# A change to a kernel

A Trainium2 kernel in Tile. Each change is traced through the code before it is run; then its result is given, and at the end why.

## The kernel

This version passes the check below. Parts that the changes do not touch are left out, as marked.

~~~python
from contextlib import ExitStack
import concourse.bass as bass
import concourse.tile as tile
from concourse import mybir
from concourse.masks import make_identity
from concourse._compat import with_exitstack
F32 = mybir.dt.float32
F16 = mybir.dt.float16
BF16 = mybir.dt.bfloat16
I32 = mybir.dt.int32
AF = mybir.ActivationFunctionType
ALU = mybir.AluOpType
AX = mybir.AxisListType
PSUM = bass.MemoryType.PSUM
DVE = mybir.EngineType.DVE
SP = mybir.EngineType.SP
N = 1250
P = 125
NC = 10
D = 512
KD = D // 128
E = 40000
EJ = E // P
WIN = 32
NW = -(-N // WIN)
GE = 256
GT = GE // 128
NG = E // GE + NW
CG = 128 // WIN
NS = -(-NG // CG)
# ... lines 31 to 38 left out
BC = 2
NB = NC // BC
BN = BC * P
# ... lines 42 to 53 left out
    return bass.AP(tensor=ap.tensor, offset=ap.offset, ap=[[0, rows], [1, n]])
def spread(eng, out, in_):
    n = out.shape[0]
    m = n - n % 16
    for rows in (slice(0, m), slice(m, n)):
        eng.dma_start(out[rows], in_[rows])
# ... lines 60 to 63 left out
        self.ident = const.tile([128, 128], F32, name="ident")
# ... lines 65 to 71 left out
    def transpose(self, out, in_):
        rows = in_.shape[0]
        self.nc.tensor.transpose(out, in_, self.ident[:rows, :rows])
    def ln_stats(self, pool, chunks, n, name):
        nc = self.nc
        mv = pool.tile([P, n, 2], F32, name=f"{name}_mv")
# ... lines 78 to 92 left out
    def rsqrt(self, pool, out, v, name):
        nc = self.nc
        n = v.shape[1]
        r = pool.tile([P, n], F32, name=f"{name}_r", bufs=2)
        nc.scalar.activation(r, v, AF.Ln, bias=self.eps[:P])
        nc.scalar.activation(r, r, AF.Exp, scale=-0.5)
        t = pool.tile([P, n], F32, name=f"{name}_t", bufs=2)
        nc.vector.tensor_tensor(t, r, r, op=ALU.mult)
        nc.vector.scalar_tensor_tensor(t, v, LN_EPS, t, op0=ALU.add, op1=ALU.mult)
        nc.vector.tensor_scalar(t, t, -0.5, 1.5, op0=ALU.mult, op1=ALU.add)
        nc.vector.tensor_tensor(out, r, t, op=ALU.mult)
    def ln_apply(self, dst, src, mv, r, i):
        self.nc.vector.tensor_scalar(dst, src, mv[:, i, 0:1], r[:, i:i + 1],
                                     op0=ALU.subtract, op1=ALU.mult)
def sort_edges(k, src, dst, attr4, attr8, sorted_d, first, then):
# ... lines 108 to 115 left out
    with ExitStack() as es:
        sp = es.enter_context(tc.tile_pool(name="sort", bufs=1, reuse_waits="tile"))
        ps = es.enter_context(tc.tile_pool(name="sort_ps", bufs=1, reuse_waits="tile", space=PSUM))
# ... lines 119 to 140 left out
        nc.gpsimd.iota(near, pattern=[[-2 * WIN, NW]], base=1, channel_multiplier=0,
                       allow_small_or_imprecise_dtypes=True)
# ... lines 143 to 170 left out
        pt = ps.tile([128, NW + 1], F32, name="pt")
        nc.tensor.matmul(pt, ones, tot, start=True, stop=True)
# ... lines 173 to 192 left out
        upto = sp.tile([128, NW], F32, name="upto")
        nc.vector.tensor_tensor_scan(upto, ones_c, ng, 0.0, op0=ALU.mult, op1=ALU.add)
# ... lines 195 to 199 left out
        nc.vector.tensor_scalar(q, q, float(NS0), None, op0=ALU.max)
        si = sp.tile([NS, 1], F32, name="si")
        nc.gpsimd.iota(si, pattern=[[0, 1]], base=0, channel_multiplier=1,
                       allow_small_or_imprecise_dtypes=True)
        ji = sp.tile([NS, CG], F32, name="ji")
        nc.gpsimd.iota(ji, pattern=[[1, CG]], base=0, channel_multiplier=0,
                       allow_small_or_imprecise_dtypes=True)
        pi = sp.tile([128, 1], F32, name="pi")
        nc.gpsimd.iota(pi, pattern=[[0, 1]], base=0, channel_multiplier=1,
                       allow_small_or_imprecise_dtypes=True)
# ... lines 210 to 218 left out
        nc.vector.scalar_tensor_tensor(g, none, float(E), g, op0=ALU.mult, op1=ALU.add)
# ... lines 220 to 222 left out
        for of, to in (("g1", "win1"), ("g", "win")):
# ... lines 224 to 235 left out
        nc.vector.tensor_reduce(gone, part, axis=AX.X, op=ALU.add)
# ... lines 237 to 240 left out
        on = cols[:, 2, :]
        nc.vector.tensor_tensor(on, win, v["win1"], op=ALU.is_equal)
        nc.vector.tensor_scalar(on, on, end, None, op0=ALU.mult)
# ... lines 244 to 249 left out
        nc.vector.tensor_tensor(tmp, on, none, op=ALU.max)
# ... lines 251 to 256 left out
            same = sp.tile([NS, CG], F32, name="same")
# ... lines 258 to 282 left out
        ident = k.ident[:NS, :NS]
        def columns(t):
            return t[:, :, None].to_broadcast([NS, CG, WIN])
        wide = sp.tile([NS, 6, CG, WIN], F32, name="wide")
        for i, t in enumerate((on, to, back[:, 0, :], back[:, 1, :], back[:, 2, :], held)):
            nc.vector.tensor_copy(wide[:, i], columns(t))
        wide = wide.rearrange("s i j n -> s i (j n)")
# ... lines 290 to 326 left out
            before = sp.tile([P, P], F32, name="before")
            nc.vector.tensor_scalar(before, dif, 0.0, None, op0=ALU.is_gt)
            pre = ps.tile([P, NW], F32, name="pre")
# ... lines 330 to 347 left out
def up_projection(k, es, x, w, xup_d):
    tc, nc = k.tc, k.nc
    up = es.enter_context(tc.tile_pool(name="up", bufs=1, reuse_waits="tile"))
    ps = es.enter_context(tc.tile_pool(name="up_ps", bufs=2, reuse_waits="tile", space=PSUM))
    words = SW - D
    at = (NC - 1) * P // 4 * 4 + 4
# ... lines 354 to 361 left out
        row = diag[:, i, at + i - c * P:][:, :4 * words]
# ... lines 363 to 370 left out
        pt = ps.tile([128, 4, 128], F32, name="pt")
# ... lines 372 to 376 left out
        po = ps.tile([P, 4, 128], F32, name="po")
# ... lines 378 to 382 left out
def edge_sums(k, tables, sorted_d, xup_d, Ws, sums_d, zero, side):
# ... lines 384 to 392 left out
    with ExitStack() as es:
        cp = es.enter_context(tc.tile_pool(name="e_const", bufs=1, reuse_waits="tile"))
        ep = es.enter_context(tc.tile_pool(name="edges", bufs=2, reuse_waits="tile"))
        ps_a = es.enter_context(tc.tile_pool(name="e_psa", bufs=1, reuse_waits="tile", space=PSUM))
        ps_w = es.enter_context(tc.tile_pool(name="e_psw", bufs=2, reuse_waits="tile", space=PSUM))
        ps_m = es.enter_context(tc.tile_pool(name="e_psm", bufs=1, reuse_waits="tile", space=PSUM))
# ... lines 399 to 415 left out
        row = cp.tile([128, WIN], F32, name="row")
        nc.gpsimd.iota(row, pattern=[[1, WIN]], base=0, channel_multiplier=0,
                       allow_small_or_imprecise_dtypes=True)
        pa = ps_a.tile([128, 8, 128], F32, name="pa")
        pc = ps_a.tile([128, 3 * 512], F32, name="pc")
        pab = pa.rearrange("p (a b) d -> p a b d", a=2)
        pays, idxs, rows, hots, nets, made, outs = {}, {}, {}, {}, {}, {}, {}
# ... lines 423 to 430 left out
            idxs[s] = ep.tile([128, TT], I32, name="idx", bufs=3)
# ... lines 432 to 501 left out
        def sums(s, t, lo=-1, hi=3):
            oh = hots[s][1]
            ms = [made[s, t, j // 2][:, j % 2] for j in range(CG)]
            first, last = s == t == 0, t == GT - 1
# ... lines 506 to 536 left out
        def store(s):
            st = nc.gpsimd.indirect_dma_start(
# ... lines 539 to 657 left out
def out_projection(k, pool, ps, w, x, sums_d, c):
# ... lines 659 to 662 left out
    at = pool.tile([128, 8, P], F32, name="at", bufs=2)
    for h in range(2):
        pt = ps.tile([128, 4, 128], F32, name="pt", bufs=3)
# ... lines 666 to 668 left out
    po = ps.tile([P, 4, 128], F32, name="po", bufs=1)
# ... lines 670 to 677 left out
def adjacency(k, pool, ps, n, sums_d, nb_d, adjT_d, b):
# ... lines 679 to 689 left out
    for r in range(0, NC, 2):
        pt = ps.tile([128, 4, 128], F32, name="pt", bufs=n)[:P].rearrange("p (j i) n -> p j i n", j=2)
# ... lines 692 to 699 left out
def grouped_moe(k, x, sums_d, nb_d, adjT_d, finish, zs_d, W_out0, W_out1, ln_g, ln_b, wg_group, wg_inner,
                W1, b1, W2, b2, gln_g, gln_b):
    tc, nc = k.tc, k.nc
    G, EX, H = 4, 8, 256
    GX = G * EX
    HC = H // 128
    SL, TS, NT = MOE_SL, MOE_TS, MOE_NT
    HS = SL // 2
# ... lines 708 to 710 left out
    with ExitStack() as es:
        mp = es.enter_context(tc.tile_pool(name="moe", bufs=1, reuse_waits="tile"))
# ... lines 713 to 728 left out
        wp = sw.enter_context(tc.tile_pool(name="moe_w", bufs=6, reuse_waits="tile"))
# ... lines 730 to 736 left out
        with ExitStack() as s1:
            tc.keep_in_program_order(nc.scalar.preload_act_table_set("natural_log_exp_and_others"))
            tp = s1.enter_context(tc.tile_pool(name="moe_t", bufs=1, reuse_waits="tile"))
            ps = s1.enter_context(tc.tile_pool(name="moe_ps1", bufs=2, reuse_waits="tile", space=PSUM))
            w_out = out_weights(k, tp, W_out0, W_out1)
            wg = tp.tile([128, KD, G + GX], F32, name="wg")
# ... lines 743 to 755 left out
            pb = ps.tile([128, GX * HC + 2 * KD], F32, name="pl")
# ... lines 757 to 761 left out
            pb = ps.tile([P, GX], F32, name="pl")
# ... lines 763 to 770 left out
            nc.gpsimd.iota(dif, pattern=[[1, P]], base=0, channel_multiplier=-1,
                           allow_small_or_imprecise_dtypes=True)
            before = tp.tile([P, P], F32, name="before")
# ... lines 774 to 777 left out
            nc.gpsimd.iota(ti, pattern=[[0, 1]], base=0, channel_multiplier=1,
                           allow_small_or_imprecise_dtypes=True)
            ei = tp.tile([P, GX], F32, name="ei")
            nc.gpsimd.iota(ei, pattern=[[SL, GX]], base=0, channel_multiplier=0,
                           allow_small_or_imprecise_dtypes=True)
            lim = tp.tile([P, GX], F32, name="lim")
            nc.gpsimd.iota(lim, pattern=[[SL, GX]], base=SL, channel_multiplier=0,
                           allow_small_or_imprecise_dtypes=True)
            rev = tp.tile([P, EX], F32, name="rev")
            nc.gpsimd.iota(rev, pattern=[[-1, EX]], base=EX, channel_multiplier=0,
                           allow_small_or_imprecise_dtypes=True)
# ... lines 789 to 812 left out
            for blk in range(NB):
                cs = slice(blk * BC, (blk + 1) * BC)
                mv = tp.tile([P, BC, 2], F32, name="mv", bufs=2)
                for i in range(BC):
                    c = blk * BC + i
                    out_projection(k, tp, ps, w_out, x, sums_d, c)
                    st = tp.tile([P, 6], F32, name="st", bufs=4)
# ... lines 820 to 830 left out
                for i in range(BC):
# ... lines 832 to 837 left out
                    nT = tp.tile([128, KD, P], F32, name="nT", bufs=2)
                    nc.scalar.copy(nT, pn[:, :, :P])
                    pl = ps.tile([P, G + GX], F32, name="pl")
# ... lines 841 to 863 left out
                pr = ps.tile([P, BC * GX], F32, name="pl")
# ... lines 865 to 867 left out
                wide = [P, BC, GX]
# ... lines 869 to 877 left out
                for i in range(BC):
                    for j in range(4):
                        st = nc.gpsimd.indirect_dma_start(
# ... lines 881 to 887 left out
                if blk == 1:
                    pre = [load(e) for e in range(6)]
            pc = ps.tile([P, GX], F32, name="pl")
            nc.tensor.matmul(pc, ones, run[:, NC, :], start=True, stop=True)
            more = tp.tile([P, GX], F32, name="more")
# ... lines 893 to 900 left out
            upto = tp.tile([P, GX], F32, name="upto")
# ... lines 902 to 911 left out
            pt = ps.tile([1, NT], F32, name="pl")
# ... lines 913 to 915 left out
            wide = [P, NC, GX]
# ... lines 917 to 951 left out
        with ExitStack() as s2:
            sp = s2.enter_context(tc.tile_pool(name="moe_s", bufs=3, reuse_waits="tile"))
            ps_z = s2.enter_context(tc.tile_pool(name="moe_psz", bufs=1, reuse_waits="tile", space=PSUM))
            ps_h = s2.enter_context(tc.tile_pool(name="moe_psh", bufs=2, reuse_waits="tile", space=PSUM))
            ps_o = s2.enter_context(tc.tile_pool(name="moe_pso", bufs=3, reuse_waits="tile", space=PSUM))
            ps_j = s2.enter_context(tc.tile_pool(name="moe_psj", bufs=1, reuse_waits="tile", space=PSUM))
            def rows(e):
# ... lines 959 to 969 left out
            def expert(turned, w1, w2, bias, halves, n, between, store):
# ... lines 971 to 981 left out
                for j in range(halves):
                    po = ps_o.tile([128, D], F32, name="po")
# ... lines 984 to 1004 left out
            with tc.If(some > 0):
                for c in range(NC):
                    for j in range(4):
                        st = nc.gpsimd.indirect_dma_start(
                            out=zs_d, out_offset=bass.IndirectOffsetOnAxis(ap=over_slot[:, c, j:j + 1],
                                                                          axis=0),
# ... lines 1011 to 1020 left out
                    b = sp.tile([128, HC], F32, name="b1")
# ... lines 1022 to 1027 left out
        with ExitStack() as s3:
            cp = s3.enter_context(tc.tile_pool(name="moe_c", bufs=2, reuse_waits="tile"))
            ps = s3.enter_context(tc.tile_pool(name="moe_ps3", bufs=1, reuse_waits="tile", space=PSUM))
            g, x1_d = finish()
            xT = g.xT
            ys, mTs, pms, pgs, ms, stats, xns, pts, phs, arows = {}, {}, {}, {}, {}, {}, {}, {}, {}, {}
# ... lines 1034 to 1040 left out
                pts[c] = ps.tile([128, 4, 128], F32, name="pt", bufs=2)
# ... lines 1042 to 1053 left out
            def gain(c):
                pgs[c] = [ps.tile([P, D], F32, name=f"pg{a}") for a in range(2)]
# ... lines 1056 to 1092 left out
            def gained(c):
                pg = pgs.pop(c)
# ... lines 1095 to 1097 left out
            def final(c):
                st = stats[c + 2]
# ... lines 1100 to 1104 left out
            def normed(c):
                st = stats[c + 2]
# ... lines 1107 to 1110 left out
                pts[-1 - c] = ps.tile([128, 4, 128], F32, name="pt", bufs=2)
# ... lines 1112 to 1127 left out
                stats[t] = cp.tile([P, 3, 4], F32, name="st", bufs=3)
# ... lines 1129 to 1170 left out
class Gat:
    def __init__(self, k, stack, xT, W, watts, a_d):
        tc, nc = k.tc, k.nc
        self.k, self.xT, self.watts, self.a_d, self.layer = k, xT, watts, a_d, 0
        pool = stack.enter_context(tc.tile_pool(name="gat", bufs=1, reuse_waits="tile", side="right"))
        self.wp = stack.enter_context(tc.tile_pool(name="gat_w", bufs=8, reuse_waits="tile", side="right"))
# ... lines 1177 to 1181 left out
    def load_w(self, W):
        kin, cols = W.shape[0] // 128, W.shape[1] // 512
        w = [[self.wp.tile([128, 512], F32, name="w") for _ in range(kin)] for _ in range(cols)]
# ... lines 1185 to 1188 left out
    def terms(self, pool, ps, tag, lo, hi):
        nc, layer = self.k.nc, self.layer
        n, kin = (hi - lo) * P, self.watts[layer].shape[1]
        pa = ps.tile([128, 4, 128], F32, name=tag, bufs=2).rearrange("p a b -> p (a b)")
        cs = slice(lo * P, hi * P)
        for i in range(kin):
            nc.tensor.matmul(pa[:8, :n], self.watts[layer][:, i, :], self.xT[:, i, cs], start=i == 0,
                             stop=i == kin - 1)
        row = pool.tile([8, 4 * P], F32, name="arow", bufs=2)
        nc.scalar.copy(row[:, :n], pa[:8, :n])
        nc.sync.dma_start(self.a_d[:, cs], row[:, :n])
        return row
    def columns(self, row, ps, tag, lo, hi):
        pa = ps.tile([128, 4, 128], F32, name=tag, bufs=2)
        for c in range(hi - lo):
            self.k.transpose(pa[:P, c, :8], row[:, c * P:(c + 1) * P])
        self.k.nc.scalar.copy(self.acol[:, lo:hi, :], pa[:P, :hi - lo, :8])
    def product(self, ps, tag, bufs, kin, half, c):
        ph = ps.tile([P, 512], F32, name=tag, bufs=bufs)
        for i in range(kin):
            self.k.nc.tensor.matmul(ph, self.xT[:, i, c * P:(c + 1) * P], self.w[half][i],
                                    start=i == 0, stop=i == kin - 1)
        return ph
# ... lines 1212 to 1221 stand in the diff
        kin = W.shape[0] // 128
        g.layer = layer
        if layer > 0:
# ... lines 1225 to 1240 stand in the diff
                    nbs[c] = np_.tile([P, N], BF16, name="nb")
                    spread(nc.sync, nbs[c], nb_d[c])
                for hd in range(lo, hi):
                    junk = np_.tile([P, N], BF16, name="junk", bufs=1)
                    nc.vector.tensor_tensor_reduce(junk, rows[hd], nbs[c], 1.0, -BIG, ALU.subtract,
                                                   ALU.max, mx[:, c, hd:hd + 1])
            def terms_rows(blk, rr, lo, hi):
                cs = slice(blk * BC, (blk + 1) * BC)
                n = hi - lo
                ad = acol[:, cs, HEADS + lo:HEADS + hi]
                mm = op.tile([P, BC, HEADS], F32, name="mm", bufs=2)[:, :, :n]
                nc.vector.tensor_tensor(mm, mx[:, cs, lo:hi], ad, op=ALU.add)
                nc.vector.scalar_tensor_tensor(mm, mm, 0.2, mm, op0=ALU.mult, op1=ALU.max)
                col = op.tile([P, HEADS, BC, 2], F32, name="col", bufs=2)
                cv = col[:, :n].rearrange("p h c a -> p c h a")
                nc.vector.tensor_tensor(cv[:, :, :, 0], ad, mm, op=ALU.subtract)
                nc.vector.scalar_tensor_tensor(cv[:, :, :, 1], ad, 0.2, mm, op0=ALU.mult,
                                               op1=ALU.subtract)
                n *= 2 * BC
                pt = ps_f.tile([128, 512], F32, name="pf")
                k.transpose(pt[:n, :P], col.rearrange("p h c a -> p (h c a)")[:, :n])
                rc = op.tile([BC * 8, P], F32, name="rc", bufs=2)
                nc.vector.tensor_copy(rc[:n], pt[:n, :P])
                r = r_d[(blk * HEADS + lo) * 2 * BC:(blk * HEADS + hi) * 2 * BC, :]
                nc.sync.dma_start(r, rc[:n])
                spread(nc.sync, rr[:, lo:hi].rearrange("p h c a n -> p (h c a n)"),
                       r.rearrange("r n -> (r n)")[None, :].to_broadcast([P, n * P]))
# ... lines 1268 to 1272 left out
            def logits(adjb, rr, hd):
                pT = []
                for half in range(2):
# ... lines 1276 to 1284 left out
                    pf = p.rearrange("p i c n -> p (i c n)")
# ... lines 1286 to 1289 left out
            def gathered(pT, hd, ps):
                for p in pT:
                    pf = p.rearrange("p i c n -> p (i c n)")
                    nc.scalar.activation(pf, pf, AF.Exp)
                o = op.tile([P, BC, HID], F32, name="o", bufs=2)
                po = [ps.tile([P, HID + 1], F32, name="po") for _ in range(BC)]
                for half, p in enumerate(pT):
                    for q in range(BC):
                        for i in range(HS):
                            c = half * HS + i
                            nc.tensor.matmul(po[q], p[:, i, q, :], h[:, c, hd, :],
                                             start=c == 0, stop=c == NC - 1)
                for q in range(BC):
                    rs = op.tile([P, 1], F32, name="rs")
                    nc.vector.tensor_scalar(rs, po[q][:, HID:], 1e-16, None, op0=ALU.add)
                    nc.vector.reciprocal(rs, rs)
                    nc.vector.tensor_scalar(o[:, q, :], po[q][:, :HID], rs, None, op0=ALU.mult)
                return o
            def turned(o, blk, hd, ps):
                pt = ps.tile([128, 2, BC, 128], F32, name="pt")
                for j in range(2):
                    for q in range(BC):
                        k.transpose(pt[:, j, q, :P], o[:, q, j * 128:(j + 1) * 128])
                for j in range(2):
                    nc.scalar.activation(
                        xT[:, 2 * hd + j, blk * BN:(blk + 1) * BN]
# ... lines 1316 to 1321 stand in the diff
                    spread(nc.sync, xc, x_d[c * P:(c + 1) * P, :])
                    nc.gpsimd.tensor_tensor(xc, xc, b, op=ALU.add)
                    pf = ps_f.tile([128, 512], F32, name="pf")
                    for i in range(KH):
                        nc.tensor.matmul(pf[:P], xT[:, i, c * P:(c + 1) * P], fw[i],
# ... lines 1327 to 1332 stand in the diff
                br = np_.tile([KH, 128], F32, name="br", bufs=1)
                nc.scalar.dma_start(br, bias.rearrange("(k p) -> k p", p=128))
                if layer > 0:
                    for lo in range(0, NC, 4):
                        hi = min(lo + 4, NC)
                        g.columns(g.terms(np_, ps_f, "pf", lo, hi), ps_f, "pf", lo, hi)
                for hd in range(HEADS):
                    spread((nc.scalar, nc.sync)[hd % 2], rows[hd], g.a_d[hd:hd + 1, :].to_broadcast([P, N]))
                nc.vector.tensor_scalar(ascol, acol[:, :, :HEADS], 0.2, None, op0=ALU.mult)
                pb = ps_f.tile([128, 512], F32, name="pf")
# ... lines 1343 to 1349 left out
                for c in range(BC):
                    maxes(c, 1, HEADS)
                terms_rows(0, ready[1], 1, HEADS)
                for half in range(2):
                    for c in range(0 if layer > 0 else 2 if half == 1 else NC, NC):
                        g.product_kept(g.product(ps_b, "ph", 3, kin, half, c), half, c)
            with ExitStack() as s3:
                ps_o = s3.enter_context(tc.tile_pool(name="gat_pso", bufs=4, reuse_waits="tile", space=PSUM))
                ps_t = s3.enter_context(tc.tile_pool(name="gat_pst", bufs=2, reuse_waits="tile", space=PSUM))
                if layer == 1:
# ... lines 1360 to 1365 stand in the diff
                    pT = ahead
                    if hd < BC and blk + 2 < NB and layer == 0:
                        maxes((blk + 2) * BC + hd, 0, HEADS)
                    if hd == 2 and blk + 1 < NB:
                        soon = block(blk + 1)
                        terms_rows(blk + 1, soon[1], 0, HEADS)
                    if hd == HEADS - 1:
                        ready = soon
                    if i + 1 < len(units):
                        ahead = logits(*ready, units[i + 1][1])
                    o = gathered(pT, hd, ps_o)
                    if before:
                        turned(*before, ps_t)
                        if layer == 1 and before[2] == HEADS - 1:
                            last(before[1])
                    before = o, blk, hd
# ... lines 1382 to 1460 stand in the diff
                nc.vector.max_index(at[:, i:i + 8], top[:, i:i + 8], cur)
                if i + 8 < CAP:
# ... lines 1463 to 1490 stand in the diff
            ps_x = s2.enter_context(tc.tile_pool(name="ec_psx", bufs=1, reuse_waits="tile", space=PSUM))
            ps_h = s2.enter_context(tc.tile_pool(name="ec_psh", bufs=1, reuse_waits="tile", space=PSUM))
            ps_o = s2.enter_context(tc.tile_pool(name="ec_pso", bufs=4, reuse_waits="tile", space=PSUM))
            def gather(e):
                g = gp.tile([HCAP, 2, D], F32, name="g")
                for j in range(2):
                    nc.gpsimd.indirect_dma_start(
                        out=g[:, j, :], out_offset=None, in_=n_d,
                        in_offset=bass.IndirectOffsetOnAxis(ap=idx[:, j, e:e + 1], axis=0))
                return g
            def turned(g):
                px = ps_x.tile([128, KD, 256], F32, name="px")
                for d in range(KD):
                    for j in range(2):
                        k.transpose(px[:, d, j * HCAP:(j + 1) * HCAP],
                                    g[:, j, d * 128:(d + 1) * 128])
# ... lines 1507 to 1518 stand in the diff
                hT = ep.tile([128, KH, CAP], F32, name="hT")
                for i in range(KH):
                    for d in range(KD):
                        nc.tensor.matmul(ph[:, i, :CAP], w1[:, d, i * 128:(i + 1) * 128], xg[:, d, :],
                                         start=d == 0, stop=d == KD - 1)
                for i in range(KH):
                    nc.scalar.activation(hT[:, i, :], ph[:, i, :CAP], AF.Gelu_apprx_tanh,
                                         bias=b1T[:, e * KH + i:e * KH + i + 1])
                if e + 1 < EX:
# ... lines 1528 to 1538 stand in the diff
                        in_=ye[:, j, :], in_offset=None, compute_op=ALU.add)
def top2(k, pool, logits, n, e, rev, hot, less):
    nc = k.nc
    shape = [P, n, e]
    left = pool.tile(shape, F32, name="t_left", bufs=2)
    t = pool.tile(shape, F32, name="t_h", bufs=2)
    best = []
    cur = logits
    for i in range(2):
        m = pool.tile([P, n], F32, name=f"t_m{i}", bufs=2)
        nc.vector.tensor_reduce(m, cur, axis=AX.X, op=ALU.max)
        nc.vector.tensor_tensor(t, cur, m[:, :, None].to_broadcast(shape), op=ALU.is_equal)
        nc.vector.tensor_tensor(t, t, rev[:, None, :].to_broadcast(shape), op=ALU.mult)
        r = pool.tile([P, n], F32, name=f"t_r{i}", bufs=2)
        nc.vector.tensor_reduce(r, t, axis=AX.X, op=ALU.max)
        nc.vector.tensor_tensor(hot[i], t, r[:, :, None].to_broadcast(shape), op=ALU.is_equal)
        if i == 0:
            nc.vector.scalar_tensor_tensor(left, hot[0], -BIG, cur, op0=ALU.mult, op1=ALU.add)
            cur = left
        best.append(m)
    nc.vector.tensor_tensor(less, best[1], best[0], op=ALU.subtract)
def att_products(k, pool, watts, layers):
    nc = k.nc
    HEADS, HID = 4, 256
    att, w = {}, {}
    def step(layer, i, j):
        W, att_src, att_dst, _ = layers[layer]
        if i == j == 0:
            att[layer] = pool.tile([128, 2, HEADS, HID], F32, name="att")
# ... lines 1568 to 1572 left out
        for hd in range(HEADS):
            junk = pool.tile([128, HID], F32, name="attj")
            nc.vector.scalar_tensor_tensor(
                junk, w[0][:, hd, :], 1.0, att[layer][:, j, hd, :], op0=ALU.mult, op1=ALU.mult,
                accum_out=watts[layer][:, i, j * HEADS + hd:j * HEADS + hd + 1])
    return [lambda layer=layer, i=i, j=j: step(layer, i, j) for layer in range(len(layers))
            for i in range(layers[layer][0].shape[0] // 128) for j in range(2)]
@with_exitstack
def kernel_body(
    ctx: ExitStack, tc: tile.TileContext,
# ... lines 1583 to 1585 left out
    gW1, att_src1, att_dst1, gb1, gW2, att_src2, att_dst2, gb2, fcW, fcb,
    gate_weight, ew1, eb1, ew2, eb2,
    out,
):
    nc = tc.nc
    const = ctx.enter_context(tc.tile_pool(name="const", bufs=1, reuse_waits="tile"))
    dram = ctx.enter_context(tc.tile_pool(name="dram", bufs=1, space=bass.MemoryType.DRAM))
    k = Ctx(tc, const)
    sorted_d = dram.tile([E + GE, PW], F32, name="sorted_d")
    xup_d = dram.tile([N, SW], F32, name="xup_d")
    sums_d = dram.tile([CARRY + 256, SUMS], F32, name="sums_d")
    nb_d = dram.tile([NC, P, N], BF16, name="nb_d")
    adjT_d = dram.tile([NB, P, NC, BN], F32, name="adjT_d")
    x1_d = dram.tile([N, D], F32, name="x1_d")
# ... lines 1600 to 1605 stand in the diff
    with ExitStack() as turned:
        with tc.tile_pool(name="xres", bufs=1, reuse_waits="tile") as xp:
            x = xp.tile([P, NC, D], F32, name="x")
            w_up = xp.tile([128, 2, 128], F32, name="w_up")
            k.keep = const
            def first():
                for c in range(0, NC, 2):
                    spread((nc.scalar, nc.sync)[c // 2 % 2], x[:, c:c + 2, :],
                           rearr_nodes(x_in)[:, c:c + 2, :])
                nc.sync.dma_start(w_up[:, 0, :], W_up0)
                nc.sync.dma_start(w_up[:, 1, :], W_up1)
            tables = sort_edges(k, src, dst, edge_attr_4, edge_attr_8, sorted_d, first,
                                lambda es: up_projection(k, es, x, w_up, xup_d))
            with tc.tile_pool(name="keep", bufs=1, reuse_waits="tile") as keep:
                zero = keep.tile([128, N], F32, name="zero")
                nc.gpsimd.memset(zero, 0.0)
                steps = att_products(k, keep, watts, layers)
# ... lines 1623 to 1625 left out
                    if 4 <= s < 4 + len(steps):
                        steps[s - 4]()
                edge_sums(k, tables, sorted_d, xup_d, (W_mlp1, W_mlp2, W_mlp3, W_mlp4), sums_d, zero,
                          side)
            def finish():
                xT = turned.enter_context(
                    tc.tile_pool(name="xT", bufs=1, reuse_waits="tile", side="right")).tile(
                    [128, 2 * KD, N], F32, name="xT")
                k.gat = Gat(k, turned, xT, gW1, watts, a_d)
# ... lines 1635 to 1642 stand in the diff
    'L0_gnn_W_mlp4', 'L0_gnn_W_out0', 'L0_gnn_W_out1',
    'L0_ffn_ln_g', 'L0_ffn_ln_b', 'L0_ffn_wg_group', 'L0_ffn_wg_inner', 'L0_ffn_W1', 'L0_ffn_b1',
    'L0_ffn_W2', 'L0_ffn_b2', 'L0_ffn_gln_g', 'L0_ffn_gln_b',
    'L1_gnn_W1', 'L1_gnn_att_src1', 'L1_gnn_att_dst1', 'L1_gnn_b1', 'L1_gnn_W2',
    'L1_gnn_att_src2', 'L1_gnn_att_dst2', 'L1_gnn_b2', 'L1_gnn_fcW', 'L1_gnn_fcb',
    'L1_ffn_gate_weight', 'L1_ffn_w1', 'L1_ffn_b1', 'L1_ffn_w2', 'L1_ffn_b2',
]
def kernel(**inputs):
    import numpy as np
# ... lines 1652 to 1655 left out
    for name in _INS:
        a = np.ascontiguousarray(inputs[name])
        arrays[f"in_{name}"] = a
        args.append(nc.dram_tensor(f"in_{name}", a.shape, mybir.dt.from_np(a.dtype),
                                   kind="ExternalInput").ap())
    args.append(nc.dram_tensor("out_x", (N, D), F32, kind="ExternalOutput").ap())
# ... lines 1662 to 1664 left out
~~~

## The check

Each version is built for the chip and then run in the instruction-level simulator with its race detector on. The run must end, and the outputs must be finite and agree with the reference within bounds. A version can fail by a data race, a semaphore race, a deadlock, NaN or inf, wrong values, a read of memory that it has not written, or a refusal by the build. The simulator fills memory that was never written with NaN and refuses most reads of bytes that still belong to an earlier tile. Tile gives a tile its slot at its first write; tiles of one tag take their slots in the order in which the code first writes them, while other ready work may be reordered; a deadlock over slots is found when the kernel is built.

## Change 1, to the kernel above

~~~diff
--- before.py
+++ after.py
@@ -1212,10 +1212,10 @@
     def product_kept(self, ph, half, c):
         self.k.nc.scalar.copy(self.h[:, c, 2 * half:2 * half + 2, 0:256],
                               ph.rearrange("p (a b) -> p a b", a=2))
-def gat(g, x_d, xo_d, nb_d, adjT_d, r_d, layers, fcW, fcb):
+def gat(g, x_d, xo_d, nb_d, adjT_d, r_d, layers, fcW, fcb, gate_weight, n_d, aff_d):
     k, xT, h, mx, acol = g.k, g.xT, g.h, g.mx, g.acol
     tc, nc = k.tc, k.nc
-    HEADS, HID = 4, 256
+    HEADS, HID, EX = 4, 256, 16
     KH = HEADS * HID // 128
     HS = NC // 2
     for layer, (W, _, _, bias) in enumerate(layers):
@@ -1225,16 +1225,17 @@
             g.w = g.load_w(W)
         with ExitStack() as sl:
             lp = sl.enter_context(tc.tile_pool(name="gat_l", bufs=1, reuse_waits="tile"))
-            rows = [lp.tile([P, N], F32, name=f"row{hd}") for hd in range(HEADS)]
             bT = lp.tile([128, KH], F32, name="bT")
             ascol = lp.tile([P, NC, HEADS], F32, name="ascol")
             if layer == 1:
                 b = lp.tile([P, D], F32, name="fcb")
                 spread(nc.scalar, b, bcast_rows(fcb, P))
-            np_ = sl.enter_context(tc.tile_pool(name="gat_nb", bufs=2, reuse_waits="tile"))
             bp = sl.enter_context(tc.tile_pool(name="gat_b", bufs=2, reuse_waits="tile"))
             ep = sl.enter_context(tc.tile_pool(name="gat_e", bufs=4, reuse_waits="tile"))
             op = sl.enter_context(tc.tile_pool(name="gat_o", bufs=4, reuse_waits="tile"))
+            rs = sl.enter_context(ExitStack())
+            np_ = rs.enter_context(tc.tile_pool(name="gat_nb", bufs=2, reuse_waits="tile"))
+            rows = [np_.tile([P, N], F32, name=f"row{hd}", bufs=1) for hd in range(HEADS)]
             nbs = {}
             def maxes(c, lo, hi):
                 if lo == 0:
@@ -1316,6 +1317,8 @@
                         .rearrange("p (q n) -> p q n", n=P), pt[:, j, :, :P], AF.Relu,
                         bias=bT[:, 2 * hd + j:2 * hd + j + 1])
             def last(blk):
+                mv = hp.tile([P, BC, 2], F32, name="mv")
+                xs = []
                 for q in range(BC):
                     c = blk * BC + q
                     xc = op.tile([P, D], F32, name="xc", bufs=2)
@@ -1327,6 +1330,44 @@
                                          start=i == 0, stop=i == KH - 1)
                     nc.vector.tensor_tensor(xc, pf[:P], xc, op=ALU.add)
                     spread(nc.sync, xo_d[c * P:(c + 1) * P, :], xc)
+                    st = hp.tile([P, 6], F32, name="st")
+                    nc.vector.bn_stats(st, xc)
+                    nc.vector.bn_aggr(mv[:, q, :], st)
+                    xs.append(xc)
+                r = hp.tile([P, BC], F32, name="r")
+                k.rsqrt(hp, r, mv[:, :, 1], "rf")
+                aff = hp.tile([P, BC, EX], F32, name="aff")
+                for q in range(BC):
+                    c = blk * BC + q
+                    n = hp.tile([P, D], F32, name="n")
+                    k.ln_apply(n, xs[q], mv, r, q)
+                    spread(nc.scalar, n_d[c * P:(c + 1) * P, :], n)
+                    pt = ps_f.tile([128, 512], F32, name="pf").rearrange("p (d n) -> p d n", d=KD)
+                    for d in range(KD):
+                        k.transpose(pt[:, d, :P], n[:, d * 128:(d + 1) * 128])
+                    nT = hp.tile([128, KD, P], F32, name="nT")
+                    nc.scalar.copy(nT, pt[:, :, :P])
+                    pl = ps_f.tile([128, 512], F32, name="pf")[:P, :EX]
+                    for d in range(KD):
+                        nc.tensor.matmul(pl, nT[:, d, :], wg[:, d, :], start=d == 0, stop=d == KD - 1)
+                    nc.vector.tensor_copy(aff[:, q, :], pl)
+                m = hp.tile([P, BC], F32, name="m")
+                wide = [P, BC, EX]
+                nc.vector.tensor_reduce(m, aff, axis=AX.X, op=ALU.max)
+                nc.vector.tensor_tensor(aff, aff, m[:, :, None].to_broadcast(wide), op=ALU.subtract)
+                nc.scalar.activation(aff, aff, AF.Exp)
+                nc.vector.tensor_reduce(m, aff, axis=AX.X, op=ALU.add)
+                nc.vector.reciprocal(m, m)
+                nc.vector.tensor_tensor(aff, aff, m[:, :, None].to_broadcast(wide), op=ALU.mult)
+                pa = ps_f.tile([128, 512], F32, name="pf").rearrange("p (q n) -> p q n", q=4)
+                for q in range(BC):
+                    k.transpose(pa[:EX, q, :P], aff[:, q, :])
+                at = hp.tile([EX, BC, P], F32, name="at")
+                nc.scalar.copy(at, pa[:EX, :BC, :P])
+                for q in range(BC):
+                    c = blk * BC + q
+                    o = c % HS * P
+                    nc.sync.dma_start(aff_d[c // HS * EX:(c // HS + 1) * EX, o:o + P], at[:, q, :])
             ps_f = sl.enter_context(tc.tile_pool(name="gat_psf", bufs=2, reuse_waits="tile", space=PSUM))
             with ExitStack() as s1:
                 ps_b = s1.enter_context(tc.tile_pool(name="gat_psb", bufs=3, reuse_waits="tile", space=PSUM))
@@ -1360,6 +1401,11 @@
                     fw = g.load_w(fcW)[0]
                 for c in range(BC, NC if layer == 1 else 2 * BC):
                     maxes(c, 0, HEADS)
+                if layer == 1:
+                    rs.close()
+                    hp = sl.enter_context(tc.tile_pool(name="gat_h", bufs=2, reuse_waits="tile"))
+                    wg = hp.tile([128, KD, EX], F32, name="wg", bufs=1)
+                    nc.scalar.dma_start(wg, gate_weight.rearrange("(k p) e -> p k e", p=128))
                 units = [(blk, hd) for blk in range(NB) for hd in range(HEADS)]
                 before = None
                 for i, (blk, hd) in enumerate(units):
@@ -1382,79 +1428,56 @@
                 turned(*before, ps_t)
                 if layer == 1:
                     last(NB - 1)
-def expert_choice(k, x_d, out, gate_weight, W1, b1, W2, b2):
+def expert_choice(k, n_d, aff_d, out, W1, b1, W2, b2):
     tc, nc = k.tc, k.nc
     EX, H = 16, 512
     CAP = N // EX * 2
     HCAP = CAP // 2
     KH = H // 128
     CAP8 = (CAP + 7) // 8 * 8
+    HN = N // 2
+    ROWS = 32 + EX
     with ExitStack() as es:
         mp = es.enter_context(tc.tile_pool(name="ec", bufs=1, reuse_waits="tile"))
-        wp = es.enter_context(tc.tile_pool(name="ec_w", bufs=4, reuse_waits="tile"))
-        dp = es.enter_context(tc.tile_pool(name="ec_d", bufs=1, space=bass.MemoryType.DRAM))
-        n_d = dp.tile([N, D], F32, name="n_d")
+        wp = es.enter_context(tc.tile_pool(name="ec_w", bufs=7, reuse_waits="tile"))
         def load_expert(e):
             w1 = wp.tile([128, KD, H], F32, name="w1")
             nc.sync.dma_start(w1, W1[e].rearrange("(k p) h -> p k h", p=128))
             w2 = wp.tile([128, KH, D], F32, name="w2")
             nc.sync.dma_start(w2, W2[e].rearrange("(k p) d -> p k d", p=128))
             return w1, w2
-        wg = mp.tile([128, KD, EX], F32, name="wg")
-        nc.scalar.dma_start(wg, gate_weight.rearrange("(k p) e -> p k e", p=128))
+        affT = mp.tile([ROWS, HN], F32, name="affT")
+        nc.vector.memset(affT, 0.0)
+        for h in range(2):
+            nc.sync.dma_start(affT[32 * h:32 * h + EX, :], aff_d[h * EX:(h + 1) * EX, :])
         b1r = mp.tile([EX * KH, 128], F32, name="b1r")
         nc.scalar.dma_start(b1r, b1.rearrange("e (k p) -> (e k) p", p=128))
-        b2r = mp.tile([EX, D], F32, name="b2r")
-        nc.scalar.dma_start(b2r, b2)
+        b2r = mp.tile([ROWS, D], F32, name="b2r")
+        for h in range(2):
+            nc.scalar.dma_start(b2r[32 * h:32 * h + EX, :], b2)
         x = mp.tile([P, NC, D], F32, name="x")
         b1T = mp.tile([128, EX * KH], F32, name="b1T")
-        aff = mp.tile([P, NC, EX], F32, name="aff")
-        affT = mp.tile([EX, N], F32, name="affT")
         gate = mp.tile([HCAP, 2, EX], F32, name="gate")
         idx = mp.tile([HCAP, 2, EX], I32, name="idx")
+        both = mp.tile([HCAP, 2, 2, ROWS], F32, name="both")
+        nc.gpsimd.memset(both, 0.0)
+        iot = mp.tile([ROWS, HN], F32, name="iot")
+        for h in range(2):
+            nc.gpsimd.iota(iot[32 * h:32 * h + EX], pattern=[[1, HN]], base=h * HN, channel_multiplier=0,
+                           allow_small_or_imprecise_dtypes=True)
+        taken = mp.tile([ROWS, HN], F32, name="taken")
         pre = []
         with tc.tile_pool(name="ec_t", bufs=1, reuse_waits="tile") as tp, \
-                tc.tile_pool(name="ec_ps1", bufs=2, reuse_waits="tile", space=PSUM) as ps:
+                tc.tile_pool(name="ec_ps1", bufs=1, reuse_waits="tile", space=PSUM) as ps:
             pb = ps.tile([128, EX * KH], F32, name="pb", bufs=1)
             k.transpose(pb, b1r)
             nc.vector.tensor_copy(b1T, pb)
+            pre += [load_expert(e) for e in range(7)]
             for c in range(NC):
-                spread(nc.sync, x[:, c, :], x_d[c * P:(c + 1) * P, :])
-            pre += [load_expert(0), load_expert(1), load_expert(2)]
-            mv = tp.tile([P, NC, 2], F32, name="mv")
-            for c in range(NC):
-                st = tp.tile([P, 6], F32, name="st", bufs=4)
-                nc.vector.bn_stats(st, x[:, c, :])
-                nc.vector.bn_aggr(mv[:, c, :], st)
-            r = tp.tile([P, NC], F32, name="r")
-            k.rsqrt(tp, r, mv[:, :, 1], "rf")
-            for c in range(NC):
-                n = tp.tile([P, D], F32, name="n", bufs=3)
-                k.ln_apply(n, x[:, c, :], mv, r, c)
-                spread(nc.scalar, n_d[c * P:(c + 1) * P, :], n)
-                pt = ps.tile([128, KD, 128], F32, name="pt")
-                for d in range(KD):
-                    k.transpose(pt[:, d, :P], n[:, d * 128:(d + 1) * 128])
-                nT = tp.tile([128, KD, P], F32, name="nT", bufs=2)
-                nc.scalar.copy(nT, pt[:, :, :P])
-                pl = ps.tile([P, EX], F32, name="pl")
-                for d in range(KD):
-                    nc.tensor.matmul(pl, nT[:, d, :], wg[:, d, :], start=d == 0, stop=d == KD - 1)
-                nc.vector.tensor_copy(aff[:, c, :], pl)
-            m = tp.tile([P, NC], F32, name="m")
-            nc.vector.tensor_reduce(m, aff, axis=AX.X, op=ALU.max)
-            nc.vector.tensor_tensor(aff, aff, m[:, :, None].to_broadcast([P, NC, EX]), op=ALU.subtract)
-            nc.scalar.activation(aff, aff, AF.Exp)
-            nc.vector.tensor_reduce(m, aff, axis=AX.X, op=ALU.add)
-            nc.vector.reciprocal(m, m)
-            nc.vector.tensor_tensor(aff, aff, m[:, :, None].to_broadcast([P, NC, EX]), op=ALU.mult)
-            for c in range(NC):
-                pa = ps.tile([EX, 128], F32, name="pl")
-                k.transpose(pa[:, :P], aff[:, c, :])
-                nc.scalar.copy(affT[:, c * P:(c + 1) * P], pa[:, :P])
-            left = tp.tile([EX, N], F32, name="left")
-            top = tp.tile([EX, CAP8], F32, name="top")
-            at = tp.tile([EX, CAP8], mybir.dt.uint32, name="at")
+                spread(nc.sync, x[:, c, :], out[c * P:(c + 1) * P, :])
+            left = tp.tile([ROWS, HN], F32, name="left")
+            top = tp.tile([ROWS, CAP8], F32, name="top")
+            at = tp.tile([ROWS, CAP8], mybir.dt.uint32, name="at")
             cur = affT
             for i in range(0, CAP, 8):
                 nc.vector.max(top[:, i:i + 8], cur)
@@ -1463,28 +1486,27 @@
                     nc.vector.match_replace(out=left, in_to_replace=top[:, i:i + 8], in_values=cur,
                                             imm_value=-1.0)
                     cur = left
-                else:
-                    last = tp.tile([EX, 8], F32, name="last")
-                    nc.vector.tensor_copy(last, top[:, i:i + 8])
-                    nc.vector.memset(last[:, CAP - i:], -1.0)
-                    nc.vector.match_replace(out=left, in_to_replace=last, in_values=cur,
-                                            imm_value=-1.0)
-            atf = tp.tile([EX, CAP8], F32, name="atf")
-            nc.vector.tensor_copy(atf, at)
-            for j in range(2):
-                pg = ps.tile([HCAP, EX], F32, name="pl")
-                k.transpose(pg, atf[:, j * HCAP:(j + 1) * HCAP])
-                nc.vector.tensor_copy(idx[:, j, :], pg)
-                pg = ps.tile([HCAP, EX], F32, name="pl")
-                k.transpose(pg, top[:, j * HCAP:(j + 1) * HCAP])
-                nc.vector.tensor_copy(gate[:, j, :], pg)
-            taken = tp.tile([EX, N], F32, name="taken")
-            nc.vector.scalar_tensor_tensor(taken, left, 0.0, affT, op0=ALU.is_lt, op1=ALU.mult)
-            for c in range(NC):
-                po = ps.tile([P, D], F32, name="pt")
-                nc.tensor.matmul(po, taken[:, c * P:(c + 1) * P], b2r, start=True, stop=True)
-                nc.vector.tensor_tensor(x[:, c, :], po, x[:, c, :], op=ALU.add)
-                spread(nc.sync, out[c * P:(c + 1) * P, :], x[:, c, :])
+            lists = tp.tile([ROWS, 2, CAP], F32, name="lists")
+            nc.vector.tensor_copy(lists[:EX, 0, :], top[:EX, :CAP])
+            nc.vector.tensor_copy(lists[:EX, 1, :], at[:EX, :CAP])
+            nc.vector.tensor_copy(lists[32:, 0, :], top[32:, CAP - 1::-1])
+            nc.vector.tensor_scalar(lists[32:, 1, :], at[32:, CAP - 1::-1], float(HN), None, op0=ALU.add)
+            pg = ps.tile([HCAP, 2, 2, 2, EX], F32, name="pg")
+            for v in range(2):
+                for h in range(2):
+                    for j in range(2):
+                        q = slice(32 * h, 32 * h + EX)
+                        nc.tensor.transpose(pg[:, v, h, j, :], lists[q, v, j * HCAP:(j + 1) * HCAP],
+                                            k.ident[q, q])
+            pair = tp.tile([HCAP, 2, 2, 2, EX], F32, name="pair")
+            nc.vector.tensor_copy(pair, pg)
+            first = tp.tile([HCAP, 2, EX], F32, name="first")
+            nc.vector.tensor_tensor(first, pair[:, 0, 0], pair[:, 0, 1], op=ALU.is_ge)
+            nc.vector.tensor_tensor(pair[:, 1, 0], pair[:, 1, 0], pair[:, 1, 1], op=ALU.subtract)
+            nc.vector.tensor_tensor(pair[:, 1, 0], pair[:, 1, 0], first, op=ALU.mult)
+            nc.vector.tensor_tensor(both[:, 1, :, :EX], pair[:, 1, 0], pair[:, 1, 1], op=ALU.add)
+            nc.vector.tensor_copy(idx, both[:, 1, :, :EX])
+            nc.vector.tensor_tensor(gate, pair[:, 0, 0], pair[:, 0, 1], op=ALU.max)
         with ExitStack() as s2:
             ep = s2.enter_context(tc.tile_pool(name="ec_e", bufs=2, reuse_waits="tile"))
             gp = s2.enter_context(tc.tile_pool(name="ec_g", bufs=3, reuse_waits="tile"))
@@ -1507,12 +1529,38 @@
                 xg = ep.tile([128, KD, CAP], F32, name="xg")
                 nc.vector.tensor_copy(xg, px[:, :, :CAP])
                 return xg
+            def second_biases():
+                nc.vector.tensor_copy(both[:, 0, :, :EX], gate)
+                nc.vector.tensor_copy(both[:, :, :, 32:], both[:, :, :, :EX])
+                rows = ep.tile([ROWS, 2, CAP], F32, name="rows", bufs=1)
+                for v in range(2):
+                    pt = ps_o.tile([128, D], F32, name="po")
+                    for j in range(2):
+                        k.transpose(pt[:ROWS, j * HCAP:(j + 1) * HCAP], both[:, v, j, :])
+                    nc.vector.tensor_copy(rows[:, v, :], pt[:ROWS, :CAP])
+                least = ep.tile([ROWS, 1], F32, name="least", bufs=1)
+                nc.vector.tensor_reduce(least, rows[:, 0, :], axis=AX.X, op=ALU.min)
+                nc.vector.scalar_tensor_tensor(rows[:, 1, :], rows[:, 0, :], least, rows[:, 1, :],
+                                               op0=ALU.is_equal, op1=ALU.mult)
+                upto = ep.tile([ROWS, 1], F32, name="upto", bufs=1)
+                nc.vector.tensor_reduce(upto, rows[:, 1, :], axis=AX.X, op=ALU.max)
+                nc.vector.tensor_scalar(taken, iot, upto, None, op0=ALU.is_le)
+                nc.vector.scalar_tensor_tensor(taken, affT, least, taken, op0=ALU.is_equal, op1=ALU.mult)
+                nc.vector.scalar_tensor_tensor(taken, affT, least, taken, op0=ALU.is_gt, op1=ALU.add)
+                nc.vector.tensor_tensor(taken, taken, affT, op=ALU.mult)
+                for c in range(NC):
+                    q, o = 32 * (c // (NC // 2)), c % (NC // 2) * P
+                    po = ps_o.tile([128, D], F32, name="po")
+                    nc.tensor.matmul(po[:P], taken[q:q + EX, o:o + P], b2r[q:q + EX, :], start=True,
+                                     stop=True)
+                    nc.vector.tensor_tensor(x[:, c, :], po[:P], x[:, c, :], op=ALU.add)
+                    spread(nc.scalar, out[c * P:(c + 1) * P, :], x[:, c, :])
             gs = [gather(0), gather(1)]
             xg = turned(gs.pop(0))
             for e in range(EX):
                 w1, w2 = pre.pop(0)
-                if e + 3 < EX:
-                    pre.append(load_expert(e + 3))
+                if e + 7 < EX:
+                    pre.append(load_expert(e + 7))
                 if e + 2 < EX:
                     gs.append(gather(e + 2))
                 ph = ps_h.tile([128, KH, 256], F32, name="ph")
@@ -1528,11 +1576,13 @@
                     xg = turned(gs.pop(0))
                 ye = gp.tile([HCAP, 2, D], F32, name="ye")
                 for j in range(2):
-                    py = ps_o.tile([P, D], F32, name="po")
+                    py = ps_o.tile([128, D], F32, name="po")
                     for i in range(KH):
                         nc.tensor.matmul(py[:HCAP], hT[:, i, j * HCAP:(j + 1) * HCAP], w2[:, i, :],
                                          start=i == 0, stop=i == KH - 1)
                     nc.scalar.activation(ye[:, j, :], py[:HCAP], AF.Copy, scale=gate[:, j, e:e + 1])
+                if e == 0:
+                    second_biases()
                 for j in range(2):
                     nc.gpsimd.indirect_dma_start(
                         out=out, out_offset=bass.IndirectOffsetOnAxis(ap=idx[:, j, e:e + 1], axis=0),
@@ -1600,6 +1650,8 @@
     a_d = dram.tile([8, N], F32, name="a_d")
     r_d = dram.tile([NC * 8, P], F32, name="r_d")
     zs_d = dram.tile([MOE_ROWS, D], F32, name="zs_d")
+    n_d = dram.tile([N, D], F32, name="n_d")
+    aff_d = dram.tile([32, N // 2], F32, name="aff_d")
     layers = (gW1, att_src1, att_dst1, gb1), (gW2, att_src2, att_dst2, gb2)
     watts = [const.tile([128, W.shape[0] // 128, 8], F32, name=f"watt{i}")
              for i, (W, _, _, _) in enumerate(layers)]
@@ -1635,8 +1687,8 @@
                 return k.gat, x1_d
             grouped_moe(k, x, sums_d, nb_d, adjT_d, finish, zs_d, W_out0, W_out1, ln_g, ln_b, wg_group, wg_inner, fW1, fb1, fW2, fb2,
                         gln_g, gln_b)
-        gat(k.gat, x1_d, out, nb_d, adjT_d, r_d, layers, fcW, fcb)
-    expert_choice(k, out, out, gate_weight, ew1, eb1, ew2, eb2)
+        gat(k.gat, x1_d, out, nb_d, adjT_d, r_d, layers, fcW, fcb, gate_weight, n_d, aff_d)
+    expert_choice(k, n_d, aff_d, out, ew1, eb1, ew2, eb2)
 _INS = [
     'x', 'src', 'dst', 'edge_attr_4', 'edge_attr_8',
     'L0_gnn_W_up0', 'L0_gnn_W_up1', 'L0_gnn_W_mlp1', 'L0_gnn_W_mlp2', 'L0_gnn_W_mlp3',
~~~

### Trace

1. Hunks in order.
- `gat` gains `gate_weight, n_d, aff_d`, `EX = 16`.
- `rows` move into `gat_nb`, now opened last under the inner stack `rs`.
- `last` gains layer norm, gate matmul, softmax and stores to `n_d`, `aff_d`; pool `hp`, PSUM tag `pf`.
- Layer 1: `rs.close()`, pool `gat_h` (bufs 2), `wg` load.
- `expert_choice`: `ec_w` bufs 4 to 7; `affT` and `taken` become [48, 625]; new `both`, `iot`; `b2r` [48, 512].
- The last-round `else` goes; two half lists merge through `lists`, `pg`, `pair`, `first`.
- `second_biases` is new, called at e = 0; prefetch depth 7; `py` [128, D].
- DRAM tiles `n_d`, `aff_d` [32, 625].

2. Is `rows` or `nbs` used after `rs.close()`? The only later call is `maxes(...)` under `and layer == 0`. In layer 1, `for c in range(BC, NC ...)` finishes all maxes before the close. The name `rs` in `gathered` is local to that function. `hp` and `wg` are bound in `gat` before `last` first runs. In layer 0, `sl` closes `ps_f`, then `rs`, then `op`, in reverse order of opening. `gat_h` per partition: `n` 2×2048, `nT` 2×2000, `at` 2×1000, `wg` 256, small statistics, about 11 KiB, against 4×5000 + 2×2500 + 2500 = 27500 bytes freed.

3. Slots in `last`. `xc` has bufs 2 and BC = 2, so both tiles in `xs` live together and fill the two slots; the next block's `xc` waits for `ln_apply` and the store, neither of which needs a later block. `pf` (bufs 2) in write order: pf q0, pf q1, pt q0, pl q0, pt q1, pl q1, pa. Each is read by the add, the `nT` copy, the `aff` copy or the `at` copy before the tile two later is written, so no cycle forms. `pt` as [128, 4, 128] gives 512 bytes per d inside one bank; written and read columns are both `:P`. `pa[:EX, :BC, :P]` is exactly the transposed part.

4. `aff_d` indices, HS = 5. c = 0: rows 0:16, columns 0:125. c = 4: columns 500:625. c = 5: rows 16:32, columns 0:125. c = 9: rows 16:32, columns 500:625. All ten blocks are written, since `last` runs for every block, ending with `last(NB - 1)`. Half h holds nodes 625h onward, matching `HN = 625`.

5. SBUF in `expert_choice`, bytes per partition. `ec_w`: 2 tags × 7 × 8192 = 114688. `ec`: `x` 20480, `affT`, `iot`, `taken` 7500, `b2r` 2048, `b1r` 512, `both` 768, `b1T` 256, `gate` and `idx` 256, total 31820. Phase 2: `xg` and `hT` 2×2×2496 = 9984, `rows` 1248, `g` and `ye` 2×3×4096 = 24576. The sum is about 182300 bytes, 178 KiB, against about 208 KiB usable. `const` holds `ident` 512 and `watts` 384; its other tiles are left out. About 30 KiB remain on the printed lines.

6. `ec_w` slots. Experts 0 to 6 fill seven slots. At e = 0, `load_expert(7)` needs expert 0's slots, released after its w1 and w2 matmuls. Do those wait behind the load on the sync queue? They need `xg`, `b1T` and expert 0's weights; the `x` loads are written before expert 7's load, and `second_biases` stores on `nc.scalar`. Nothing expert 0 needs stands behind it. At e = 8 expert 15 loads; `pre` empties at e = 15.

7. Top-k over 48 rows. CAP = 156, HCAP = 78, CAP8 = 160; i runs 0 to 152. `affT` is zeroed on all 48 rows, so rows 16:32 are written data. Round 0 finds eight zeros there and replaces them by -1; 152 replacements in 625 leave enough. At i = 152 columns 152:160 are written, with no replacement. `lists` reads only rows 0:16 and 32:48, columns 0:156, so the repeated values of rows 16:32 never leave `top` and `at`.

8. Reversed reads. `top[32:, CAP - 1::-1]` is elements 155 down to 0, 156 of them, start partition 32 for input and output. The Trainium skill, "VectorE: DVE Perf Modes", counts step -1 as a valid stream step. `at` is uint32 with values below 625, exact in the fp32 ALU after adding 625.0.

9. `pg` is 2·2·2·16·4 = 512 bytes, one bank. The transposes with h = 0 read partitions 0:16 and those with h = 1 read 32:48, with `k.ident[q, q]` starting on the same partition as the data. Those are two row tiles writing one bank. The Trainium skill, "PSUM — Partial Sum Buffer", says different row tiles must not access one bank at once, that software must order them, and that such writes into one bank and quadrant raise a collision. Issue order: (v0,h0,j0), (v0,h0,j1), (v0,h1,j0), and so on. The third writes `pg[:, 0, 1, 0]` from row tile 32 directly after row tile 0 wrote `pg[:, 0, 0, 1]`, both on partitions 0:78, quadrants 0 to 2. What orders them? The regions are disjoint, so no data dependency exists, and Tile gives two TensorE instructions on one bank queue order only, which does not suffice across row tiles. Matmuls of distinct row groups run concurrently with starts a few nanoseconds apart. No instruction stands between them, and both halves share the single tile `pg`. The conflict stands at three h switches.

10. The merge. List A descends, list B ascends; the elementwise maximum of A[i] and B[155-i] is the top 156 of the union. `first` uses `is_ge`, favouring the lower half; index = (a-b)·first + b selects a or b exactly. Nodes stay unique within each scatter. `pair` is fully written by the copy of `pg`.

11. `second_biases`. `both` was zeroed, so columns 16:32 are defined, and `rows` rows 16:32 are zero. `iot` rows 16:32: the two `iota` calls write `iot[0:16]` and `iot[32:48]`, and no memset covers `iot`. `tensor_scalar(taken, iot, upto, ...)` reads all 48 rows, so rows 16:32 are read unwritten, NaN fill or bytes left by a `gat` tile. If refused, that is a memory-read fault; if NaN, `is_le` yields 0, and the matmuls read only rows 0:16 and 32:48. The bias matmuls switch row tile at c = 5, but each has its own `po` tile. The `out` stores precede the accumulating scatter through the dependency on `out`.

12. Weighing. The `pg` transposes of step 9 run in phase 1, before `second_biases`, since `gate` depends on them; the missing order is in the code on every schedule. The `iot` read of step 11 comes later and may be refused. Space and slots close. The forecast is a PSUM bank conflict in `pg`, with the unwritten `iot` rows second.

Verdict before the run: it fails with a data race (chance of passing: 14 in 100).

### Result

The version failed with a data race.

~~~text
PsumBankConflict: PSUM bank conflict (core 0): PE WRITE(pg_20159) and the earlier PE WRITE(pg_20159) both use PSUM bank 1, partitions 0-31, and nothing orders them: the earlier instruction is PE instruction #6916 and engine PE is only synchronized with PE instructions through #6914. PSUM collision: two Tensor Engine matmuls from different row tiles (stationary operands at SBUF partitions 0 and 32, tiling mode 32x128) write the same PSUM bank quadrant (partitions 0-77 and 0-77) without ordering. The PE array runs different row tiles of one tiling mode concurrently; on trn2 this is NRT error 1004 (PSUM_COLLISION) at 4 or more fp32 columns per matmul and silently wrong sums at 1-2 columns.
Prior Instruction I-20161 :  PE Matmult out=[dt.float32@pg_20159_set+16:[[128, 78], [1, 16]]] in=[dt.float32@ident_60_set:[[128, 16], [1, 16]], dt.float32@lists_20154_set+78:[[312, 16], [1, 78]]] start_tensor_calc=True stop_tensor_calc=True is_transpose=True tile_size=(32, 128) tile_position=(0, 0) 
Current Instruction I-20162 :  PE Matmult wait:S[DVE_49]>=2906 out=[dt.float32@pg_20159_set+32:[[128, 78], [1, 16]]] in=[dt.float32@ident_60_set+4128:[[128, 16], [1, 16]], dt.float32@lists_20154_set+9984:[[312, 16], [1, 78]]] start_tensor_calc=True stop_tensor_calc=True is_transpose=True tile_size=(32, 128) tile_position=(32, 0) 
~~~

## Trying a fix

Step 9 names it: I-20161 writes `pg` at +16 from row tile 0 and I-20162 at +32 from row tile 32, both in bank 1, with PE synchronised only through #6914. Each half needs its own bank. Step 11's unwritten rows 16:32 of `iot` are mended as well.

~~~diff
--- before.py
+++ after.py
@@ -1463,4 +1463,5 @@
         nc.gpsimd.memset(both, 0.0)
         iot = mp.tile([ROWS, HN], F32, name="iot")
+        nc.vector.memset(iot, 0.0)
         for h in range(2):
             nc.gpsimd.iota(iot[32 * h:32 * h + EX], pattern=[[1, HN]], base=h * HN, channel_multiplier=0,
@@ -1492,13 +1493,14 @@
             nc.vector.tensor_copy(lists[32:, 0, :], top[32:, CAP - 1::-1])
             nc.vector.tensor_scalar(lists[32:, 1, :], at[32:, CAP - 1::-1], float(HN), None, op0=ALU.add)
-            pg = ps.tile([HCAP, 2, 2, 2, EX], F32, name="pg")
+            pg = [ps.tile([HCAP, 2, 2, EX], F32, name=f"pg{h}") for h in range(2)]
             for v in range(2):
                 for h in range(2):
                     for j in range(2):
                         q = slice(32 * h, 32 * h + EX)
-                        nc.tensor.transpose(pg[:, v, h, j, :], lists[q, v, j * HCAP:(j + 1) * HCAP],
+                        nc.tensor.transpose(pg[h][:, v, j, :], lists[q, v, j * HCAP:(j + 1) * HCAP],
                                             k.ident[q, q])
             pair = tp.tile([HCAP, 2, 2, 2, EX], F32, name="pair")
-            nc.vector.tensor_copy(pair, pg)
+            for h in range(2):
+                nc.vector.tensor_copy(pair[:, :, h], pg[h])
             first = tp.tile([HCAP, 2, EX], F32, name="first")
             nc.vector.tensor_tensor(first, pair[:, 0, 0], pair[:, 0, 1], op=ALU.is_ge)
~~~

`pg0` then receives only row tile 0 and `pg1` only row tile 32, so no bank sees both. With `pb` the pool holds three of eight banks. The two copies fill all of `pair`. The memset on VectorE gives `iot` rows 16:32 a value and both `iota` calls wait for it. The bias matmuls reuse a `po` slot only after its read. What remains is an unseen fault in the merge or in `second_biases`, which the first run may not have reached. Chance of passing: 83 in 100.

The patched version passed the check.

The pass confirms that, with one bank per half, the build and the simulator find no conflict; it was not run on a chip. The patch cures the fault and keeps the transposes and the merge. "Each half needs its own bank" was too strict: a wait between the writes of the two row tiles would also meet the rule. It gives up one more PSUM bank, and the two `iota` calls now wait for a VectorE memset. No run tested the `iot` memset alone, so the need for it is not proven.

## Why change 1 failed

The rule comes from the Trainium skill, "PSUM — Partial Sum Buffer", and the message agrees: different row tiles may not write one bank and quadrant at once, and software must order them. With 16 fp32 columns per transpose, an overlap on a chip gives error 1004 (not run). Before the change these transposes all started at partition 0, so one row tile made them all.

The trace in hindsight. The forecast was right, and step 9 decided it; its three h switches recount correctly. Step 2 is false in "27500 bytes freed": in layer 1 `gat_nb` also holds `br` (512) and `arow` (2 × 2000), giving 32012, and both are used only before `rs.close()`. Step 5's `watts` 384 rests on weight shapes that are not printed. Step 11's "if NaN, `is_le` yields 0" was a guess. Its unwritten read of `iot` is absent from the patched version; whether that read alone would be refused is not run. The pass of the patched version settles space and slots for the build.

To carry over. When a change places matmul or transpose inputs at different start partitions such as 0 and 32, list the PSUM banks and quadrants that each row tile writes. In one bank and quadrant, disjoint columns do not keep two row tiles of one tiling mode apart, and neither does TensorE queue order: giving each row tile its own bank, or ordering their writes, cures it.
